# A change to a kernel

A Trainium2 kernel in raw Bass. Each change is traced through the code before it is run; then its result is given, and at the end why.

## The inputs

From the reference program:

~~~python
kernel_name = 'mk_adj_resnorm_d1_adj_r2_06c082'
_drawn_inputs = setup_inputs
def setup_inputs(seed: int=0):
    np.random.seed(seed)
    _w = jnp.asarray
    def _rec_inputs():
        import jax
        import jax.numpy as jnp
        _gk = jax.random.key(seed)
        x = -0.0002928 + 1 * jax.random.normal(jax.random.fold_in(_gk, 1), (8, 2048, 128), jnp.float32)
        _a = jax.random.bernoulli(jax.random.fold_in(_gk, 2), 0.0078125, (8, 2048, 2048))
        _a = jnp.logical_or(_a, jnp.eye(2048, dtype=bool))
        _af = _a.astype(jnp.float32)
        _af = _af * jax.random.uniform(jax.random.fold_in(_gk, 3), (8, 2048, 2048), jnp.float32, 0.05, 1)
        adj = _af
        return (x, adj)
    x, adj = _rec_inputs()
    def _L0_gnn_setup():
        import jax, jax.numpy as jnp
        import numpy as np
        ALPHA = 0.2
        MLP_ALPHA = 0.01
        EPS = 1e-05
        def leaky(x, a):
            return jnp.where(x >= 0, x, a * x)
        key = jax.random.key(seed)
        ks = jax.random.split(key, 12)
        B, N, FIN, FOUT, K = (4, 2048, 128, 128, 64)
        s = 0.05
        return {'h': jax.random.normal(ks[0], (B, N, FIN), jnp.float32), 'adj': jax.random.uniform(ks[1], (B, N, N), jnp.float32), 'W': jax.random.normal(ks[2], (FIN, FOUT), jnp.float32) * s, 'a': jax.random.normal(ks[3], (FOUT, 1), jnp.float32) * s, 'ln_g': jnp.ones((FOUT,), jnp.float32), 'ln_b': jnp.zeros((FOUT,), jnp.float32), 'W1': jax.random.normal(ks[4], (FOUT, FOUT), jnp.float32) * s, 'b1': jnp.zeros((FOUT,), jnp.float32), 'W2': jax.random.normal(ks[5], (FOUT, FOUT), jnp.float32) * s, 'b2': jnp.zeros((FOUT,), jnp.float32), 'W3': jax.random.normal(ks[6], (FOUT, FOUT), jnp.float32) * s, 'b3': jnp.zeros((FOUT,), jnp.float32), 'k': K}
    _L0_gnn_all = _L0_gnn_setup()
    _L0_gnn_in = {k: v for k, v in _L0_gnn_all.items() if k in ('W', 'a', 'ln_g', 'ln_b', 'W1', 'b1', 'W2', 'b2', 'W3', 'b3')}
    del _L0_gnn_all
    return {'x': x, 'adj': adj, 'L0_gnn_W': _L0_gnn_in['W'], 'L0_gnn_a': _L0_gnn_in['a'], 'L0_gnn_ln_g': _L0_gnn_in['ln_g'], 'L0_gnn_ln_b': _L0_gnn_in['ln_b'], 'L0_gnn_W1': _L0_gnn_in['W1'], 'L0_gnn_b1': _L0_gnn_in['b1'], 'L0_gnn_W2': _L0_gnn_in['W2'], 'L0_gnn_b2': _L0_gnn_in['b2'], 'L0_gnn_W3': _L0_gnn_in['W3'], 'L0_gnn_b3': _L0_gnn_in['b3']}
def setup_inputs(seed=0):
    import zlib
    import numpy as np
    out = dict(_drawn_inputs(seed))
    spreads = {'L0_gnn_ln_g': (1.0, 0.2),
     'L0_gnn_ln_b': (0.0, 0.1),
     'L0_gnn_b1': (0.0, 0.1),
     'L0_gnn_b2': (0.0, 0.1),
     'L0_gnn_b3': (0.0, 0.1)}
    factors = {'adj': 6.205, 'L0_gnn_a': 5.857}
    for name, (base, spread) in spreads.items():
        noise = np.random.default_rng([zlib.crc32(name.encode()), seed]).standard_normal(out[name].shape)
        drawn = base * np.exp(spread * noise) if base else spread * noise
        out[name] = jnp.asarray(drawn.astype(out[name].dtype))
    for name, factor in factors.items():
        out[name] = (out[name] * factor).astype(out[name].dtype)
    return out
~~~

## The kernel

This version passes the check below.

~~~python
import concourse.bass as bass
from concourse import mybir
from contextlib import ExitStack
B, N, F, BLK = 8, 2048, 128, 64
P = 128
TG = 4
ROWS = TG * P
GROUPS = B * N // ROWS
GPB = N // ROWS
BG = ROWS // BLK
EPS = 1e-5
SLOPE_E, SLOPE = 0.2, 0.01
FIRST, LAST = -2, GROUPS + 3
LOOP_FROM, LOOP_TO = 6, 30
class Group:
    def __init__(self, i, k):
        self.i, self.k = i, k
    def __add__(self, d):
        return Group(self.i, self.k + d)
    def __sub__(self, d):
        return Group(self.i, self.k - d)
    def real(self):
        return not isinstance(self.i, int) or 0 <= 4 * self.i + self.k < GROUPS
    def ring(self, size):
        return self.k % size
    def batch(self):
        return self.i + self.k // GPB
    def done(self, per=1):
        return self.i * (4 * per) + (self.k + 1) * per
    def dma_done(self, dmas=1):
        return (self.i + self.k // 4 + 1) * (16 * dmas)
def wait(eng, sem, group, per=1):
    if isinstance(group.i, int) and group.done(per) <= 0:
        return
    eng.wait_ge(sem, group.done(per))
def slots(eng, slot, late=0):
    for n in range(FIRST, LOOP_FROM - late):
        slot(Group(0, n))
    with eng.Fori(LOOP_FROM // 4, LOOP_TO // 4) as i:
        for k in range(4):
            slot(Group(i, LOOP_FROM % 4 + k - late))
    for n in range(LOOP_TO - late, LAST + 1):
        slot(Group(0, n))
def program(nc, x, adj, W, a, ln_g, ln_b, W1, b1, W2, b2, W3, b3, out):
    f32, bf16 = mybir.dt.float32, mybir.dt.bfloat16
    ALU, ACT, AX = mybir.AluOpType, mybir.ActivationFunctionType, mybir.AxisListType
    ctx = ExitStack()
    with ctx:
        def sb(name, shape, dt=f32):
            return ctx.enter_context(nc.sbuf_tensor(name, shape, dt))
        def ps(name, shape, dt=f32):
            return ctx.enter_context(nc.psum_tensor(name, shape, dt))
        def sem(name):
            return ctx.enter_context(nc.semaphore(name))
        W_sb, W1_sb, W2_sb, W3_sb = (sb(f"{n}_sb", [P, F]) for n in ("W", "W1", "W2", "W3"))
        a_sb, b1_sb, b2_sb = (sb(f"{n}_sb", [P, 1]) for n in ("a", "b1", "b2"))
        g_bc, b_bc, b3_bc = (sb(f"{n}_bc", [P, F]) for n in ("g", "b", "b3"))
        WT = sb("WT", [P, F])
        WW1 = sb("WW1", [P, F])
        wa_bc = sb("wa_bc", [P, F])
        a_wide = sb("a_wide", [P, P])
        Wc, W3c, b3c = sb("Wc", [P, F]), sb("W3c", [P, F]), sb("b3c", [P, F])
        wmean = sb("wmean", [P, 3])
        ident = sb("ident", [P, P])
        ones_f = sb("ones_f", [P, P])
        ones = sb("ones", [P, P], bf16)
        b3_hi, b3_mid, b3_lo = (sb(f"b3_{n}", [P, F], bf16) for n in ("hi", "mid", "lo"))
        b3_rest, b3_rest2 = sb("b3_rest", [P, F]), sb("b3_rest2", [P, F])
        b3_rows = sb("b3_rows", [P, TG, F], bf16)
        b3_sel = sb("b3_sel", [P, F])
        b3_sel2 = sb("b3_sel2", [P, F])
        eps = sb("eps", [P, 1])
        xt = [sb(f"x{i}", [P, TG, F]) for i in range(4)]
        at = [sb(f"adj{i}", [P, TG, BLK]) for i in range(4)]
        xw = [sb(f"xw{i}", [P, TG, F]) for i in range(2)]
        e_x = [sb(f"e_x{i}", [P, TG]) for i in range(2)]
        e_lk = [sb(f"e_lk{i}", [P, TG]) for i in range(2)]
        score = [sb(f"score{i}", [P, TG, BLK]) for i in range(2)]
        smax = [sb(f"smax{i}", [P, TG]) for i in range(2)]
        prob = [sb(f"prob{i}", [P, TG, BLK]) for i in range(2)]
        psum_ = [sb(f"probsum{i}", [P, TG]) for i in range(2)]
        pinv = [sb(f"probinv{i}", [P, TG]) for i in range(2)]
        pT = [sb(f"pT{i}", [P, TG, 2, BLK]) for i in range(2)]
        sx = [sb(f"sx{i}", [P, ROWS]) for i in range(2)]
        y1 = [sb(f"y1_{i}", [P, ROWS]) for i in range(2)]
        y2 = [sb(f"y2_{i}", [P, ROWS]) for i in range(2)]
        up1 = [sb(f"up1_{i}", [P, ROWS]) for i in range(2)]
        up2 = [sb(f"up2_{i}", [P, ROWS]) for i in range(2)]
        b1_up, b2_up = sb("b1_up", [P, 1]), sb("b2_up", [P, 1])
        b1_s, b2_s, b2_all, b2_wide = sb("b1_s", [P, 1]), sb("b2_s", [P, 1]), sb("b2_all", [P, 1]), sb("b2_wide", [P, P])
        junk = sb("junk", [P, 2, TG, F])
        ssq = [sb(f"ssq{i}", [P, TG]) for i in range(2)]
        u = [sb(f"u{i}", [P, TG, F]) for i in range(4)]
        t1 = [sb(f"t{i}", [P, TG, F]) for i in range(2)]
        r = [sb(f"r{i}", [P, TG, F]) for i in range(2)]
        stats = sb("stats", [P, 2, TG, 6])
        mv = [sb(f"mv{i}", [P, TG, 2]) for i in range(2)]
        o = [sb(f"o{i}", [P, TG, F]) for i in range(4)]
        small = lambda n: [[sb(f"{n}{j}{i}", [P, TG]) for i in range(2)] for j in range(2)]
        var, lnv, y0, y0sq, corr, rstd = (small(n) for n in ("var", "lnv", "y0_", "y0sq", "corr", "rstd"))
        nmr = [sb(f"nmr{i}", [P, TG]) for i in range(2)]
        pt_ps = [ps(f"pt_ps{i}", [P, 512]) for i in range(2)]
        sx_ps, y1_ps, y2_ps = ps("sx_ps", [P, 512]), ps("y1_ps", [P, 512]), ps("y2_ps", [P, 512])
        z_ps = [ps(f"z_ps{i}", [P, TG, F]) for i in range(2)]
        w_loaded = sem("w_loaded")
        const_made = sem("const_made")
        setup_pe = sem("setup_pe")
        setup_dve = sem("setup_dve")
        x_loaded = [sem(f"x_loaded{i}") for i in range(4)]
        adj_loaded = [sem(f"adj_loaded{i}") for i in range(4)]
        stored = [sem(f"stored{i}") for i in range(4)]
        xw_made = sem("xw_made")
        e_summed = sem("e_summed")
        e_made = sem("e_made")
        scaled = sem("scaled")
        max_made = sem("max_made")
        shifted = sem("shifted")
        exp_made = sem("exp_made")
        sum_made = sem("sum_made")
        inv_made = sem("inv_made")
        prob_made = sem("prob_made")
        transposed = sem("transposed")
        pT_made = sem("pT_made")
        sx_done = sem("sx_done")
        sx_made = sem("sx_made")
        l1_done = sem("l1_done")
        up1_made = sem("up1_made")
        up2_made = sem("up2_made")
        y1_made = sem("y1_made")
        l2_done = sem("l2_done")
        y2_made = sem("y2_made")
        z_done = sem("z_done")
        ssq_made = sem("ssq_made")
        u_made = sem("u_made")
        t_made = sem("t_made")
        r_made = sem("r_made")
        stats_made = sem("stats_made")
        mv_made = sem("mv_made")
        var_made, ln_made, y0_made, sq_made, corr_made, rstd_made = (
            [sem(f"{n}{j}") for j in range(2)]
            for n in ("var_made", "ln_made", "y0_made", "sq_made", "corr_made", "rstd_made"))
        nmr_made = sem("nmr_made")
        o_made = sem("o_made")
        x_flat = x.rearrange("b n f -> (b n) f")
        out_flat = out.rearrange("b n f -> (b n) f")
        def rows_of(flat, g):
            return bass.AP(tensor=flat.tensor, offset=g.i * (4 * ROWS * F) + g.k * (ROWS * F),
                           ap=[[F, P], [P * F, TG], [1, F]])
        def blocks_of(g, t):
            step = BLK * (N + 1)
            return bass.AP(tensor=adj.tensor, offset=g.batch() * (N * N) + ((g.k % GPB) * BG + t) * step,
                           ap=[[N, BLK], [2 * step, TG], [1, BLK]])
        def wide(v):
            return v[:, :].rearrange("p (s o) -> p s o", o=1).broadcast_to([P, TG, BLK])
        def each_tile(v):
            return v[:, :].rearrange("p (o f) -> p o f", o=1).broadcast_to([P, TG, F])
        block = ctx.enter_context(nc.Block())
        @block.sync
        def _(sync):
            def load(g):
                if not g.real():
                    return
                wait(sync, sx_done, g - 4)
                wait(sync, u_made, g - 4)
                sync.dma_start(xt[g.ring(4)][:, :, :], rows_of(x_flat, g)).then_inc(x_loaded[g.ring(4)], 16)
                wait(sync, scaled, g - 4)
                for t in range(2):
                    sync.dma_start(at[g.ring(4)][BLK * t:BLK * t + BLK, :, :],
                                   blocks_of(g, t)).then_inc(adj_loaded[g.ring(4)], 16)
            def slot(n):
                load(n + 4)
                g = n - 4
                if g.real():
                    wait(sync, o_made, g)
                    sync.dma_start(rows_of(out_flat, g), o[g.ring(4)][:, :, :]).then_inc(stored[g.ring(4)], 16)
            load(Group(0, 0))
            weights = [(W_sb, W), (a_sb, a), (W1_sb, W1), (W3_sb, W3), (W2_sb, W2)]
            for dst, src in weights:
                sync.dma_start(dst[:, :], src[:, :]).then_inc(w_loaded, 16)
            for dst, src in ((b1_sb, b1), (b2_sb, b2)):
                sync.dma_start(dst[:, :], src.rearrange("(p o) -> p o", o=1)).then_inc(w_loaded, 16)
            for dst, src in ((g_bc, ln_g), (b_bc, ln_b), (b3_bc, b3)):
                sync.dma_start(dst[:, :], src.rearrange("(o f) -> o f", o=1).broadcast_to([P, F])).then_inc(w_loaded, 16)
            load(Group(0, 1))
            slots(sync, slot, late=2)
            for k in range(4):
                sync.wait_ge(stored[k], 16 * (GROUPS // 4))
        @block.gpsimd
        def _(pool):
            pool.memset(ident[:, :], 0.0).then_inc(const_made, 1)
            pool.memset(ones_f[:, :], 1.0).then_inc(const_made, 1)
            pool.wait_ge(const_made, 1)
            pool.affine_select(out=ident[:, :], in_=ident[:, :], compare_op=ALU.not_equal, fill=1.0,
                               base=0, pattern=[[-1, P]], channel_multiplier=1).then_inc(const_made, 1)
            pool.memset(ones[:, :], 1.0).then_inc(const_made, 1)
            pool.memset(eps[:, :], EPS).then_inc(const_made, 1)
            pool.memset(b3_rows[:, :, :], 0.0).then_inc(const_made, 1)
            for i in range(2):
                pool.memset(pT[i][:, :, :, :], 0.0).then_inc(const_made, 1)
            pool.wait_ge(setup_dve, 3)
            def slot(n):
                g = n - 4
                if g.real():
                    wait(pool, r_made, g)
                    if not isinstance(g.i, int) or g.k >= 4:
                        pool.wait_ge(stored[g.ring(4)], (g - 4).dma_done())
                g = n + 1
                if g.real():
                    wait(pool, inv_made, g)
                    wait(pool, exp_made, g)
                    pool.tensor_tensor(prob[g.ring(2)][:, :, :], prob[g.ring(2)][:, :, :],
                                       wide(pinv[g.ring(2)]), ALU.mult).then_inc(prob_made, 1)
                g = n + 2
                if g.real():
                    pool.wait_ge(x_loaded[g.ring(4)], g.dma_done())
                    wait(pool, e_summed, g - 2)
                    pool.tensor_tensor(xw[g.ring(2)][:, :, :], xt[g.ring(4)][:, :, :], each_tile(wa_bc),
                                       ALU.mult).then_inc(xw_made, 1)
                g = n - 4
                if g.real():
                    pool.wait_ge(const_made, 8)
                    wait(pool, rstd_made[1], g)
                    wait(pool, nmr_made, g)
                    for s in range(TG):
                        last = pool.tensor_scalar(o[g.ring(4)][:, s, :], r[g.ring(2)][:, s, :],
                                                  rstd[1][g.ring(2)][:, s:s + 1], nmr[g.ring(2)][:, s:s + 1],
                                                  op0=ALU.mult, op1=ALU.add)
                    last.then_inc(o_made, 1)
                g = n + 2
                if g.real():
                    pool.wait_ge(adj_loaded[g.ring(4)], g.dma_done(2))
                    wait(pool, e_made, g)
                    wait(pool, exp_made, g - 2)
                    pool.tensor_tensor(score[g.ring(2)][:, :, :], at[g.ring(4)][:, :, :],
                                       wide(e_lk[g.ring(2)]), ALU.mult).then_inc(scaled, 1)
                    wait(pool, max_made, g)
                    wait(pool, scaled, g)
                    pool.tensor_tensor(score[g.ring(2)][:, :, :], score[g.ring(2)][:, :, :],
                                       wide(smax[g.ring(2)]), ALU.subtract).then_inc(shifted, 1)
            slots(pool, slot)
        @block.vector
        def _(dve):
            dve.wait_ge(w_loaded, 16 * 10)
            dve.wait_ge(const_made, 8)
            V = nc.vector
            V.tensor_scalar(a_wide[:, :], ones_f[:, :], a_sb[:, 0:1], None, op0=ALU.mult).then_inc(setup_dve, 1)
            dve.wait_ge(setup_pe, 1)
            V.tensor_copy(WT[:, :], sx_ps[:, 0:P]).then_inc(setup_dve, 1)
            dve.wait_ge(setup_pe, 2)
            V.tensor_copy(wa_bc[:, :], y1_ps[:, 0:F]).then_inc(setup_dve, 1)
            dve.wait_ge(setup_pe, 3)
            V.tensor_copy(WW1[:, :], y2_ps[:, 0:F]).then_inc(setup_dve, 1)
            done = 4
            for j, (src, dst) in enumerate(((W_sb, Wc), (W3_sb, W3c), (b3_bc, b3c))):
                V.tensor_reduce(wmean[:, j:j + 1], src[:, :], op=ALU.add, axis=AX.X).then_inc(setup_dve, 1)
                dve.wait_ge(setup_dve, done + 1)
                V.tensor_scalar(wmean[:, j:j + 1], wmean[:, j:j + 1], 1.0 / F, None, op0=ALU.mult).then_inc(setup_dve, 1)
                dve.wait_ge(setup_dve, done + 2)
                V.tensor_scalar(dst[:, :], src[:, :], wmean[:, j:j + 1], None, op0=ALU.subtract).then_inc(setup_dve, 1)
                done += 3
            def then(instruction):
                nonlocal done
                instruction.then_inc(setup_dve, 1)
                done += 1
                dve.wait_ge(setup_dve, done)
            then(V.tensor_scalar(b1_up[:, :], b1_sb[:, :], 1 - SLOPE, None, op0=ALU.mult))
            then(V.tensor_scalar(b1_s[:, :], b1_sb[:, :], SLOPE, None, op0=ALU.mult))
            dve.wait_ge(setup_pe, 4)
            then(V.tensor_tensor(b2_all[:, :], b2_sb[:, :], y1_ps[:, F:F + 1], ALU.add))
            then(V.tensor_scalar(b2_up[:, :], b2_all[:, :], 1 - SLOPE, None, op0=ALU.mult))
            then(V.tensor_scalar(b2_s[:, :], b2_all[:, :], SLOPE, None, op0=ALU.mult))
            then(V.tensor_scalar(b2_wide[:, :], ones_f[:, :], b2_s[:, 0:1], None, op0=ALU.mult))
            dve.wait_ge(setup_pe, 5)
            then(V.tensor_tensor(b3c[:, :], b3c[:, :], y2_ps[:, F:2 * F], ALU.add))
            then(V.tensor_copy(b3_hi[:, :], b3c[:, :]))
            then(V.tensor_tensor(b3_rest[:, :], b3c[:, :], b3_hi[:, :], ALU.subtract))
            then(V.tensor_copy(b3_mid[:, :], b3_rest[:, :]))
            then(V.tensor_tensor(b3_rest2[:, :], b3_rest[:, :], b3_mid[:, :], ALU.subtract))
            then(V.tensor_copy(b3_lo[:, :], b3_rest2[:, :]))
            then(V.tensor_scalar(b3_sel[:, :], b3_hi[:, :], ident[:, 0:1], None, op0=ALU.mult))
            then(V.scalar_tensor_tensor(b3_sel2[:, :], b3_mid[:, :], ident[:, 1:2], b3_sel[:, :], op0=ALU.mult, op1=ALU.add))
            then(V.scalar_tensor_tensor(b3_sel[:, :], b3_lo[:, :], ident[:, 2:3], b3_sel2[:, :], op0=ALU.mult, op1=ALU.add))
            V.tensor_copy(b3_rows[:, :, :], each_tile(b3_sel)).then_inc(setup_dve, 1)
            def newton(j, g, step):
                q = g.ring(2)
                if step == 0:
                    wait(dve, y0_made[j], g)
                    V.tensor_tensor(y0sq[j][q][:, :], y0[j][q][:, :], y0[j][q][:, :], ALU.mult).then_inc(sq_made[j], 1)
                elif step == 1:
                    wait(dve, sq_made[j], g)
                    V.scalar_tensor_tensor(corr[j][q][:, :], y0sq[j][q][:, :], -0.5, var[j][q][:, :],
                                           op0=ALU.mult, op1=ALU.mult).then_inc(corr_made[j], 1)
                else:
                    wait(dve, corr_made[j], g)
                    V.scalar_tensor_tensor(rstd[j][q][:, :], corr[j][q][:, :], 1.5, y0[j][q][:, :],
                                           op0=ALU.add, op1=ALU.mult).then_inc(rstd_made[j], 1)
            def leaky(dst, src_ps, up):
                return V.scalar_tensor_tensor(dst[:, :], src_ps[:, :], SLOPE, up[:, :], op0=ALU.mult, op1=ALU.add)
            def slot(n):
                up, cur, prev, n1, n2 = n + 1, n, n - 1, n - 3, n - 4
                front = n + 2
                if up.real():
                    q = up.ring(2)
                    wait(dve, exp_made, up)
                    V.tensor_reduce(psum_[q][:, :], prob[q][:, :, :], op=ALU.add, axis=AX.X).then_inc(sum_made, 1)
                if n1.real():
                    q = n1.ring(2)
                    wait(dve, ssq_made, n1, TG)
                    V.tensor_scalar(var[0][q][:, :], ssq[q][:, :], 1.0 / F, EPS, op0=ALU.mult,
                                    op1=ALU.add).then_inc(var_made[0], 1)
                    newton(0, n1, 0)
                if up.real():
                    q = up.ring(2)
                    wait(dve, sum_made, up)
                    V.reciprocal(pinv[q][:, :], psum_[q][:, :]).then_inc(inv_made, 1)
                if n1.real():
                    wait(dve, var_made[0], n1)
                    newton(0, n1, 1)
                if n2.real():
                    newton(1, n2, 0)
                if n1.real():
                    newton(0, n1, 2)
                if n2.real():
                    newton(1, n2, 1)
                if cur.real():
                    dve.wait_ge(x_loaded[cur.ring(4)], cur.dma_done())
                    wait(dve, r_made, cur - 4)
                    V.tensor_tensor(u[cur.ring(4)][:, :, :], xt[cur.ring(4)][:, :, :], each_tile(b_bc),
                                    ALU.add).then_inc(u_made, 1)
                if n2.real():
                    newton(1, n2, 2)
                if n1.real():
                    q = n1.ring(2)
                    wait(dve, rstd_made[0], n1)
                    wait(dve, r_made, n1 - 2)
                    for s in range(TG):
                        last = V.scalar_tensor_tensor(t1[q][:, s, :], z_ps[q][:, s, :], rstd[0][q][:, s:s + 1],
                                                      g_bc[:, :], op0=ALU.mult, op1=ALU.mult)
                    last.then_inc(t_made, 1)
                if prev.real():
                    q = prev.ring(2)
                    wait(dve, up2_made, prev)
                    wait(dve, z_done, prev - 2)
                    leaky(y2[q], y2_ps, up2[q]).then_inc(y2_made, 1)
                if n2.real():
                    q = n2.ring(2)
                    wait(dve, rstd_made[1], n2)
                    V.scalar_tensor_tensor(nmr[q][:, :], mv[q][:, :, 0], -1.0, rstd[1][q][:, :],
                                           op0=ALU.mult, op1=ALU.mult).then_inc(nmr_made, 1)
                if n1.real():
                    q = n1.ring(2)
                    wait(dve, t_made, n1)
                    wait(dve, u_made, n1)
                    wait(dve, o_made, n1 - 2)
                    V.tensor_tensor(r[q][:, :, :], t1[q][:, :, :], u[n1.ring(4)][:, :, :], ALU.add).then_inc(r_made, 1)
                if front.real():
                    q = front.ring(2)
                    wait(dve, e_summed, front)
                    wait(dve, scaled, front - 2)
                    V.scalar_tensor_tensor(e_lk[q][:, :], e_x[q][:, :], SLOPE_E, e_x[q][:, :],
                                           op0=ALU.mult, op1=ALU.max).then_inc(e_made, 1)
                if n1.real():
                    q = n1.ring(2)
                    wait(dve, r_made, n1)
                    wait(dve, mv_made, n1 - 2)
                    for s in range(TG):
                        last = V.bn_stats(stats[:, q, s, :], r[q][:, s, :])
                    last.then_inc(stats_made, 1)
                if front.real():
                    q = front.ring(2)
                    wait(dve, scaled, front)
                    wait(dve, shifted, front - 2)
                    V.tensor_reduce(smax[q][:, :], score[q][:, :, :], op=ALU.max, axis=AX.X).then_inc(max_made, 1)
                if cur.real():
                    q = cur.ring(2)
                    wait(dve, up1_made, cur)
                    wait(dve, l2_done, cur - 2)
                    leaky(y1[q], y1_ps, up1[q]).then_inc(y1_made, 1)
                if n1.real():
                    q = n1.ring(2)
                    dve.wait_ge(const_made, 8)
                    wait(dve, stats_made, n1)
                    wait(dve, nmr_made, n1 - 2)
                    for s in range(TG):
                        last = V.bn_aggr(mv[q][:, s, :], stats[:, q, s, :])
                    last.then_inc(mv_made, 1)
                    wait(dve, mv_made, n1)
                    V.tensor_scalar(var[1][q][:, :], mv[q][:, :, 1], EPS, None, op0=ALU.add).then_inc(var_made[1], 1)
            slots(dve, slot)
        @block.scalar
        def _(act):
            S = nc.scalar
            act.preload_act_table_set("natural_log_exp_and_others")
            act.wait_ge(w_loaded, 16 * 10)
            act.wait_ge(const_made, 8)
            act.wait_ge(setup_dve, 19)
            def root(j, g):
                q = g.ring(2)
                wait(act, var_made[j], g)
                S.activation(lnv[j][q][:, :], var[j][q][:, :], ACT.Ln).then_inc(ln_made[j], 1)
            def root_exp(j, g):
                q = g.ring(2)
                wait(act, ln_made[j], g)
                wait(act, rstd_made[j], g - 2)
                S.activation(y0[j][q][:, :], lnv[j][q][:, :], ACT.Exp, scale=-0.5).then_inc(y0_made[j], 1)
            def squares(g, tiles):
                q = g.ring(2)
                wait(act, z_done, g)
                wait(act, var_made[0], g - 2)
                for s in tiles:
                    wait(act, ssq_made, g - 2, TG)
                    S.activation(junk[:, q, s, :], z_ps[q][:, s, :], ACT.Square,
                                 accum_out=ssq[q][:, s:s + 1]).then_inc(ssq_made, 1)
            def slot(n):
                front, up, prev, back, n2 = n + 2, n + 1, n - 1, n - 2, n - 4
                if n2.real():
                    root(1, n2)
                if back.real():
                    squares(back, (0, 1))
                if n2.real():
                    root_exp(1, n2)
                if n.real():
                    q = n.ring(2)
                    wait(act, sx_done, n)
                    wait(act, z_done, n - 2)
                    S.activation(sx[q][:, :], sx_ps[:, :], ACT.Copy).then_inc(sx_made, 1)
                if back.real():
                    squares(back, (2,))
                if prev.real():
                    q = prev.ring(2)
                    wait(act, l2_done, prev)
                    wait(act, y2_made, prev - 2)
                    S.activation(up2[q][:, :], y2_ps[:, :], ACT.Relu, bias=b2_up[:, 0:1],
                                 scale=1 - SLOPE).then_inc(up2_made, 1)
                if up.real():
                    q = up.ring(2)
                    wait(act, transposed, up)
                    wait(act, sx_done, up - 2)
                    for half in range(2):
                        for t in range(2):
                            last = S.activation(
                                pT[q][BLK * t:BLK * t + BLK, half:TG:2, t, :],
                                pt_ps[q][BLK * half:BLK * half + BLK, 0:2 * P].rearrange(
                                    "p (h t i) -> p h t i", h=2, t=2)[:, :, t, :], ACT.Copy)
                    last.then_inc(pT_made, 1)
                if front.real():
                    q = front.ring(2)
                    wait(act, xw_made, front)
                    wait(act, e_made, front - 2)
                    for s in range(TG):
                        last = S.activation(xw[q][:, s, :], xw[q][:, s, :], ACT.Identity, accum_out=e_x[q][:, s:s + 1])
                    last.then_inc(e_summed, 1)
                if n.real():
                    q = n.ring(2)
                    wait(act, l1_done, n)
                    wait(act, y1_made, n - 2)
                    S.activation(up1[q][:, :], y1_ps[:, :], ACT.Relu, bias=b1_up[:, 0:1],
                                 scale=1 - SLOPE).then_inc(up1_made, 1)
                if back.real():
                    squares(back, (3,))
                    q = back.ring(2)
                    wait(act, ssq_made, back, TG)
                    S.activation(lnv[0][q][:, :], ssq[q][:, :], ACT.Ln, scale=1.0 / F, bias=eps[:, 0:1]).then_inc(ln_made[0], 1)
                if front.real():
                    q = front.ring(2)
                    wait(act, shifted, front)
                    wait(act, transposed, front - 2)
                    S.activation(prob[q][:, :, :], score[q][:, :, :], ACT.Exp).then_inc(exp_made, 1)
                if back.real():
                    root_exp(0, back)
            slots(act, slot)
        @block.tensor
        def _(pe):
            T = nc.tensor
            pe.wait_ge(w_loaded, 16 * 10)
            pe.wait_ge(const_made, 3)
            T.transpose(sx_ps[:, 0:P], W_sb[:, :], ident[:, :]).then_inc(setup_pe, 1)
            pe.wait_ge(setup_dve, 2)
            T.matmul(y1_ps[:, 0:F], a_wide[:, :], WT[:, :], start=True, stop=True).then_inc(setup_pe, 1)
            T.matmul(y2_ps[:, 0:F], WT[:, :], W1_sb[:, :], start=True, stop=True).then_inc(setup_pe, 1)
            pe.wait_ge(setup_dve, 15)
            T.matmul(y1_ps[:, F:F + 1], W2_sb[:, :], b1_s[:, :], start=True, stop=True).then_inc(setup_pe, 1)
            pe.wait_ge(setup_dve, 19)
            T.matmul(y2_ps[:, F:2 * F], b2_wide[:, :], W3c[:, :], start=True, stop=True).then_inc(setup_pe, 1)
            def layer(out_ps, weights, rhs):
                return T.matmul(out_ps[:, :], weights[:, :], rhs[:, :], start=True, stop=True)
            def slot(n):
                up, prev = n + 1, n - 1
                if n.real():
                    q = n.ring(2)
                    wait(pe, pT_made, n)
                    pe.wait_ge(x_loaded[n.ring(4)], n.dma_done())
                    wait(pe, sx_made, n - 1)
                    if isinstance(n.i, int) and n.k == 0:
                        pe.wait_ge(setup_dve, 29)
                    for s in range(TG):
                        last = T.matmul(sx_ps[:, s * P:(s + 1) * P], xt[n.ring(4)][:, s, :],
                                        pT[q][:, s, :, :].rearrange("p t i -> p (t i)"), start=True, stop=True)
                    last.then_inc(sx_done, 1)
                if prev.real():
                    wait(pe, y1_made, prev)
                    wait(pe, y2_made, prev - 1)
                    layer(y2_ps, W2_sb, y1[prev.ring(2)]).then_inc(l2_done, 1)
                if up.real():
                    q = up.ring(2)
                    wait(pe, prob_made, up)
                    wait(pe, pT_made, up - 2)
                    for h in range(2):
                        last = T.transpose(pt_ps[q][:, h * P:(h + 1) * P],
                                           prob[q][:, 2 * h:2 * h + 2, :].rearrange("p t j -> p (t j)"), ident[:, :])
                    last.then_inc(transposed, 1)
                if n.real():
                    wait(pe, sx_made, n)
                    wait(pe, y1_made, n - 1)
                    layer(y1_ps, WW1, sx[n.ring(2)]).then_inc(l1_done, 1)
                if prev.real():
                    q = prev.ring(2)
                    wait(pe, t_made, prev - 2)
                    T.matmul(z_ps[q][:, :, :].rearrange("p s f -> p (s f)"), ones[:, :],
                             b3_rows[:, :, :].rearrange("p s f -> p (s f)"), start=True, stop=False)
                    for s in range(TG):
                        T.matmul(z_ps[q][:, s, :], sx[q][:, s * P:(s + 1) * P], Wc[:, :], start=False, stop=False)
                    wait(pe, y2_made, prev)
                    for s in range(TG):
                        last = T.matmul(z_ps[q][:, s, :], y2[q][:, s * P:(s + 1) * P], W3c[:, :], start=False,
                                        stop=s == TG - 1)
                    last.then_inc(z_done, 1)
            slots(pe, slot)
_NAMES = ["x", "adj"] + ["L0_gnn_" + n for n in ("W", "a", "ln_g", "ln_b", "W1", "b1", "W2", "b2", "W3", "b3")]
def kernel(**inputs):
    import numpy as np
    import concourse.bacc as bacc
    from concourse.bass_utils import run_bass_kernel_spmd
    nc = bacc.Bacc("TRN2", target_bir_lowering=False, num_devices=1)
    arrays, args = {}, []
    for name in _NAMES:
        array = np.ascontiguousarray(inputs[name])
        arrays[f"in_{name}"] = array
        args.append(nc.dram_tensor(f"in_{name}", array.shape, mybir.dt.from_np(array.dtype), kind="ExternalInput").ap())
    args.append(nc.dram_tensor("out", (B, N, F), mybir.dt.float32, kind="ExternalOutput").ap())
    program(nc, *args)
    done = run_bass_kernel_spmd(nc, [arrays], core_ids=[0])
    return done.results[0]["out"]
~~~

## The check

Each version is built for the chip and then run in the instruction-level simulator with its race detector on. The run must end, and the outputs must be finite and agree with the reference within bounds. A version can fail by a data race, a semaphore race, a deadlock, NaN or inf, wrong values, a read of memory that it has not written, or a refusal by the build. The simulator fills memory that was never written with NaN and refuses most reads of bytes that still belong to an earlier tile. The race detector takes semaphore waits and drains, with what follows from them, as order. Queue order serves between TensorE's matmuls and transposes, except in the row-tile case below; on another engine it does not order a compute instruction's write after an earlier compute instruction's read, whatever the distance. It also counts as data races, when nothing orders them, two engines on one PSUM bank and 32-partition quadrant, reads included; two matmuls from different row tiles of one tiling mode into one bank and quadrant; and two Pool instructions in which different Q7 cores both read or both write the same 16 partitions, the cores being counted from each operand's start partition. A wait on an engine's compute instruction covers its earlier compute instructions. Most reads of SBUF or PSUM bytes last written under another tensor's name are refused, padding included.

## Change 1, to the kernel above

~~~diff
--- before.py
+++ after.py
@@ -10,8 +10,8 @@
 BG = ROWS // BLK
 EPS = 1e-5
 SLOPE_E, SLOPE = 0.2, 0.01
-FIRST, LAST = -2, GROUPS + 3
-LOOP_FROM, LOOP_TO = 6, 30
+FIRST, LAST = -3, GROUPS + 3
+LOOP_FROM, LOOP_TO = 5, 29
 class Group:
     def __init__(self, i, k):
         self.i, self.k = i, k
@@ -212,31 +212,33 @@
                                        wide(pinv[g.ring(2)]), ALU.mult).then_inc(prob_made, 1)
                 g = n + 2
                 if g.real():
-                    pool.wait_ge(x_loaded[g.ring(4)], g.dma_done())
-                    wait(pool, e_summed, g - 2)
-                    pool.tensor_tensor(xw[g.ring(2)][:, :, :], xt[g.ring(4)][:, :, :], each_tile(wa_bc),
-                                       ALU.mult).then_inc(xw_made, 1)
-                g = n - 4
-                if g.real():
-                    pool.wait_ge(const_made, 8)
-                    wait(pool, rstd_made[1], g)
-                    wait(pool, nmr_made, g)
-                    for s in range(TG):
-                        last = pool.tensor_scalar(o[g.ring(4)][:, s, :], r[g.ring(2)][:, s, :],
-                                                  rstd[1][g.ring(2)][:, s:s + 1], nmr[g.ring(2)][:, s:s + 1],
-                                                  op0=ALU.mult, op1=ALU.add)
-                    last.then_inc(o_made, 1)
-                g = n + 2
-                if g.real():
                     pool.wait_ge(adj_loaded[g.ring(4)], g.dma_done(2))
                     wait(pool, e_made, g)
                     wait(pool, exp_made, g - 2)
                     pool.tensor_tensor(score[g.ring(2)][:, :, :], at[g.ring(4)][:, :, :],
                                        wide(e_lk[g.ring(2)]), ALU.mult).then_inc(scaled, 1)
+                g = n + 3
+                if g.real():
+                    pool.wait_ge(x_loaded[g.ring(4)], g.dma_done())
+                    wait(pool, e_summed, g - 2)
+                    pool.tensor_tensor(xw[g.ring(2)][:, :, :], xt[g.ring(4)][:, :, :], each_tile(wa_bc),
+                                       ALU.mult).then_inc(xw_made, 1)
+                g = n + 2
+                if g.real():
                     wait(pool, max_made, g)
                     wait(pool, scaled, g)
                     pool.tensor_tensor(score[g.ring(2)][:, :, :], score[g.ring(2)][:, :, :],
                                        wide(smax[g.ring(2)]), ALU.subtract).then_inc(shifted, 1)
+                g = n - 4
+                if g.real():
+                    pool.wait_ge(const_made, 8)
+                    wait(pool, rstd_made[1], g)
+                    wait(pool, nmr_made, g)
+                    for s in range(TG):
+                        last = pool.tensor_scalar(o[g.ring(4)][:, s, :], r[g.ring(2)][:, s, :],
+                                                  rstd[1][g.ring(2)][:, s:s + 1], nmr[g.ring(2)][:, s:s + 1],
+                                                  op0=ALU.mult, op1=ALU.add)
+                    last.then_inc(o_made, 1)
             slots(pool, slot)
         @block.vector
         def _(dve):
@@ -298,7 +300,7 @@
                 return V.scalar_tensor_tensor(dst[:, :], src_ps[:, :], SLOPE, up[:, :], op0=ALU.mult, op1=ALU.add)
             def slot(n):
                 up, cur, prev, n1, n2 = n + 1, n, n - 1, n - 3, n - 4
-                front = n + 2
+                front, ahead = n + 2, n + 3
                 if up.real():
                     q = up.ring(2)
                     wait(dve, exp_made, up)
@@ -353,12 +355,6 @@
                     wait(dve, u_made, n1)
                     wait(dve, o_made, n1 - 2)
                     V.tensor_tensor(r[q][:, :, :], t1[q][:, :, :], u[n1.ring(4)][:, :, :], ALU.add).then_inc(r_made, 1)
-                if front.real():
-                    q = front.ring(2)
-                    wait(dve, e_summed, front)
-                    wait(dve, scaled, front - 2)
-                    V.scalar_tensor_tensor(e_lk[q][:, :], e_x[q][:, :], SLOPE_E, e_x[q][:, :],
-                                           op0=ALU.mult, op1=ALU.max).then_inc(e_made, 1)
                 if n1.real():
                     q = n1.ring(2)
                     wait(dve, r_made, n1)
@@ -376,6 +372,12 @@
                     wait(dve, up1_made, cur)
                     wait(dve, l2_done, cur - 2)
                     leaky(y1[q], y1_ps, up1[q]).then_inc(y1_made, 1)
+                if ahead.real():
+                    q = ahead.ring(2)
+                    wait(dve, e_summed, ahead)
+                    wait(dve, scaled, ahead - 2)
+                    V.scalar_tensor_tensor(e_lk[q][:, :], e_x[q][:, :], SLOPE_E, e_x[q][:, :],
+                                           op0=ALU.mult, op1=ALU.max).then_inc(e_made, 1)
                 if n1.real():
                     q = n1.ring(2)
                     dve.wait_ge(const_made, 8)
@@ -401,7 +403,8 @@
             def root_exp(j, g):
                 q = g.ring(2)
                 wait(act, ln_made[j], g)
-                wait(act, rstd_made[j], g - 2)
+                if j == 0:
+                    wait(act, rstd_made[j], g - 2)
                 S.activation(y0[j][q][:, :], lnv[j][q][:, :], ACT.Exp, scale=-0.5).then_inc(y0_made[j], 1)
             def squares(g, tiles):
                 q = g.ring(2)
@@ -443,10 +446,11 @@
                                 pt_ps[q][BLK * half:BLK * half + BLK, 0:2 * P].rearrange(
                                     "p (h t i) -> p h t i", h=2, t=2)[:, :, t, :], ACT.Copy)
                     last.then_inc(pT_made, 1)
-                if front.real():
-                    q = front.ring(2)
-                    wait(act, xw_made, front)
-                    wait(act, e_made, front - 2)
+                ahead = n + 3
+                if ahead.real():
+                    q = ahead.ring(2)
+                    wait(act, xw_made, ahead)
+                    wait(act, e_made, ahead - 2)
                     for s in range(TG):
                         last = S.activation(xw[q][:, s, :], xw[q][:, s, :], ACT.Identity, accum_out=e_x[q][:, s:s + 1])
                     last.then_inc(e_summed, 1)
~~~

### Trace

1. The hunks, in order.
 - Constants: `FIRST` goes from -2 to -3, and `LOOP_FROM, LOOP_TO` from 6, 30 to 5, 29. Every engine's `slots` is affected, including the sync queue.
 - Pool: `scaled` of n+2 now comes first, then the `xw` product of n+3 (was n+2), then `shifted` of n+2, then `o` of n-4. Touches `score`, `xw`, `o`, `x_loaded`, `adj_loaded`.
 - Vector: `ahead = n + 3`; `e_lk` is made for n+3, after `y1`.
 - Scalar: `root_exp` drops the `rstd_made` wait for j=1; the `Identity` sums run for n+3.
 - The sync body itself is not edited.

2. Loop arithmetic for engines with `late=0`. The prologue runs n=-3..4. `Fori(5 // 4, 29 // 4)` is i=1..6 with k=1..4, so n=5..28. The tail is 29..35. Coverage is complete. The smallest n-4 inside the loop is 1, which is real. Pool's `(g - 4).dma_done()` there has k=-7, so at i=1 it is (1-2+1)*16=0, a wait that holds at once. This closes for four engines.

3. Sync with `late=2`, prologue. `range(-3, 3)` gives n=-3..2, and `slot` begins with `load(n + 4)`. At n=-3 that is `load(Group(0, 1))`. Is group 1 loaded elsewhere? Yes: just before `slots`, `load(Group(0, 1))` still stands. With the old `FIRST=-2` the first slot loaded group 2; now group 1 is loaded twice in succession.

4. What orders the two loads of group 1? Inside `load`, `wait(sync, sx_done, g - 4)` has group -3: done is -3+1=-2, and `wait` returns without a wait. The same holds for `u_made` and `scaled`. So the queue receives, with nothing between the copies:
 - x rows of group 1 into `xt[1]`, `x_loaded[1]` +16;
 - two adj DMAs into `at[1]`, `adj_loaded[1]` +16 each;
 - the same three again, to the same bytes.
 The Trainium skill's DMA page says that two DMAs through the same engine or queue are not ordered, and that a completion semaphore is the only ordering. The second write of `xt[1]` is therefore unordered with the first. The bytes carried are equal, but the detector goes by accesses, not by values.

5. What else do the duplicates break? `x_loaded[1]` now ends group 1 at 32, while `dma_done()` of group 1 is (0+0+1)*16=16. Pool at slot -2 (n+3=1) waits `x_loaded[1]` >= 16, which the first load can meet, or a mixture of both DMAs' increments. It then reads `xt[1]` while the second copy may still be writing it. Vector's `u` and TensorE's reads of `xt[1]` wait for the same 16. For group 5 the wait is 32, which the two group 1 loads already satisfy. That is a stale-count fault as well, both a data race and a semaphore race, and later than the first write pair.

6. Sync loop, first trip. `LOOP_FROM % 4 + k - late` is 1+0-2=-1, so n is `Group(i, -1)`, which is 3 at i=1. `g = n - 4` is `Group(i, -5)`, group -1. `real()` returns True because i is not an int. `wait(sync, o_made, g)` asks for 4-4=0, which holds. The store then reads `o[3]` (ring -5 % 4 = 3) and writes at offset 262144-5*65536=-65536 elements. `o[3]` is first written for group 3 in pool slot 7. The store issues after `load(7)`, which waits `sx_done` of group 3 (PE slot 3), so the store can be issued with `o[3]` never written, and its destination lies before `out`. In the old code the loop began at n=4, g=0. This is a second definite fault: an out-of-bounds store of unwritten memory. It is reached only after group 3 has gone through TensorE.

7. Pool order, slot n. `scaled` of n+2 waits `e_made` of n+2, made in vector slot n-1. `xw` of n+3 waits `e_summed` of n+1, made in scalar slot n-2, so ring 2 reuse is guarded. `shifted` waits `max_made` of n+2, which vector makes in slot n before `y1`. `y1` needs `up1` from scalar, which sits after `e_summed` of n+3, which needs `xw` of n+3, issued before `shifted`. No cycle appears.

8. `o` moved to the end: it waits `nmr_made` of n-4 from vector slot n, issued before `max_made`. Vector's `o_made` wait for n-5 in slot n is met by pool slot n-1. This closes.

9. `e_lk` of n+3 overwrites ring 2 of n+1, whose reader is `scaled` of n+1: `wait(dve, scaled, ahead - 2)` closes it. `e_x` of n+3 waits `e_made` of n+1 on scalar, which closes too.

10. The removed `rstd_made[1]` wait: `y0[1]` of n-4 overwrites ring data of n-6, last read by `newton(1, ., 2)` in vector slot n-2. `root(1, n2)` waits `var_made[1]` of n-4, made in vector slot n-1, at its end. A wait on that instruction covers the earlier ones on vector, so the removal closes.

11. The reordering of steps 7 to 10 is sound; the constants are not. Two faults are certain. The store of group -1 would be an out-of-bounds access or an unwritten read, but it comes after four groups' loads and PE slot 3. The duplicated load of group 1 comes before the first slot does any work: two unordered DMA writes to `xt[1]` and `at[1]`, with consumers that a first 16 can release. The count on `x_loaded[1]` is also ambiguous, but the write pair is met before any wait on it. The forecast is a data race on the group 1 load buffers.

Verdict before the run: it fails with a data race (chance of passing: 2 in 100).

### Result

The version failed with a data race.

~~~text
RaceCondition: Single-core race (core 0)
WRITE(x1) without proper synchronization with prior op WRITE(x1) that updates x_loaded1 to 16, but this WRITE only waited on x_loaded1 >= 0. Both are SDMA packets (numbered per (queue, engine) ring, over the whole run, in the order their producers registered them): prior is packets on HWDGE queue of SP (qSPDynamicHW) engines 0,1,2,3,4,5,6,7,8,9,10,11,12,13,14,15 (#13 on engine 0); current is packets on HWDGE queue of SP (qSPDynamicHW) engines 0,1,2,3,4,5,6,7,8,9,10,11,12,13,14,15 (#16 on engine 0): same ring (engine 0), but no packet from #13 up to (not including) #16 carries DMB or WB, and a  [cut]
Prior Instruction I-65 :  SP DMACopy out=[dt.float32@x1_set:[[512, 128], [128, 4], [1, 128]]] in=[dt.float32@in_x_set+65536:[[128, 128], [16384, 4], [1, 128]]] queue=qSPDynamicHW mode=Copy oob_is_err=True cce_op=AluOpType.bypass single_packet=False ant_dge_precooked=True  update:S[x_loaded1]+=16
Current Instruction I-68 :  SP DMACopy out=[dt.float32@x1_set:[[512, 128], [128, 4], [1, 128]]] in=[dt.float32@in_x_set+65536:[[128, 128], [16384, 4], [1, 128]]] queue=qSPDynamicHW mode=Copy oob_is_err=True cce_op=AluOpType.bypass single_packet=False ant_dge_precooked=True  update:S[x_loaded1]+=16
~~~

## Trying a fix

Steps 3 and 4 found it: I-65 and I-68, packets #13 and #16 in the cut message, both write `x1`, the second having waited only for `x_loaded1` >= 0. The repair must load group 1 once and also end step 6's group -1 store by starting sync's loop at slot 4.

~~~diff
--- before.py
+++ after.py
@@ -182,6 +182,5 @@
             for dst, src in ((g_bc, ln_g), (b_bc, ln_b), (b3_bc, b3)):
                 sync.dma_start(dst[:, :], src.rearrange("(o f) -> o f", o=1).broadcast_to([P, F])).then_inc(w_loaded, 16)
-            load(Group(0, 1))
-            slots(sync, slot, late=2)
+            slots(sync, slot, late=1)
             for k in range(4):
                 sync.wait_ge(stored[k], 16 * (GROUPS // 4))
~~~

Slot -3 now makes the only load of group 1, after the weights. With `late=1` sync runs -3..3, then `Group(i, k)` for 4..27, then 28..35, so the first looped store is group 0 and the queue carries the original sequence. Thirty-two loads and stores restore every count. The risk left is an ordering fault in the moved Pool, Vector and Scalar work that the early stop hid; steps 7 to 10 and the dependency chains make that unlikely. Chance of passing: 90 in 100.

The patched version passed the check.

The run confirms that the patched version, which was not run on a chip, passes the check. The patch cures the fault: group 1 is loaded once and the group -1 store is gone. It adds no wait and gives up no part of the change. The removal of the group -1 store was tested only together with the load, and the moved Pool, Vector and Scalar work passed as a whole; no hunk is proven alone.

## Why change 1 failed

The Trainium skill's DMA page decides: a shared queue does not order a later DMA's write after an earlier DMA's write to the same bytes; a wait on the first one's completion semaphore does. Within one ring, where no packet from the earlier one up to (not including) the later one carries DMB or WB, only a later packet's write after an earlier packet's read is ordered. Before the change `FIRST` of -2 made the first slot load group 2, so the line `load(Group(0, 1))` was the only load of group 1. With -3 the first slot loads it again, with no wait between.

A chip would be harmed, by the code's arithmetic (not run). The two writes carry equal bytes, but `x_loaded[1]` reaches 32 after group 1, and group 5 waits for at least 32, so its readers may take group 1's rows. With `late=2` the loop also stores group -1 at element -65536 of `out`.

The trace in hindsight. The forecast was right. Step 4 decided it, with step 3 finding the second `load(Group(0, 1))`.

One count is short. Step 11 places the bad store "after four groups' loads"; the explicit loads, the prologue's `load` of groups 1 to 6 and the first loop trip's group 7 put eight groups' loads, 0 to 7, ahead of it. Two more clauses of step 11 are wrong. The second load does not come "before the first slot does any work": it is itself the work of sync's slot -3, as step 3 says. "A first 16" releases only readers of `xt[1]`; the reader of `at[1]` waits for `dma_done(2)`, which is 32.

The first result settles that equal bytes do not excuse the pair, and that two writes of the same bytes on one queue, with no wait between them, are not let pass. Step 6's store of group -1 recounts correctly but was not reached in that run; the patched version lacks it, since `late=1` starts the loop's stores at group 0. Steps 7 to 10 recount, and their reordering stands unchanged in the patched version, which passed.

To carry over. When a shared slot range such as `FIRST` or `LOOP_FROM` moves, recompute for every engine, unedited ones included, the first prologue trip against explicit preloads and the first loop trip with its `late` offset. In this kernel, whose waits count one load and one store for each group, each group should be loaded and stored exactly once.
